# A change to a kernel

A Trainium2 kernel in raw Bass. Each change is traced through the code before it is run; then its result is given, and at the end why.

## The inputs

The reference program's inputs, by name, type and shape:

~~~text
L0_attn_hidden_states: float32 [2, 1024, 256]
L0_attn_Wqkv_w: float32 [4096, 256]
L0_attn_Wqkv_b: float32 [4096]
L0_attn_lambda_q1: float32 [128]
L0_attn_lambda_k1: float32 [128]
L0_attn_lambda_q2: float32 [128]
L0_attn_lambda_k2: float32 [128]
L0_attn_subln_w: float32 [256]
L0_attn_out_w: float32 [256, 2048]
L0_attn_out_b: float32 [256]
L0_ffn_W1: float32 [1024, 256]
L0_ffn_W2: float32 [256, 1024]
L0_ffn_W3: float32 [1024, 256]
L1_attn_Wq: float32 [256, 256]
L1_attn_bq: float32 [256]
L1_attn_Wk: float32 [256, 256]
L1_attn_bk: float32 [256]
L1_attn_Wv: float32 [256, 256]
L1_attn_bv: float32 [256]
L1_attn_Wo: float32 [256, 256]
L1_attn_bo: float32 [256]
L1_ffn_w12: float32 [8, 256, 256]
L1_ffn_w3: float32 [8, 256, 128]
L1_ffn_router_w: float32 [8, 256]
L1_ffn_expert_bias: float32 [8]
L1_ffn_sw1: float32 [1024, 256]
L1_ffn_sw2: float32 [1024, 256]
L1_ffn_sw3: float32 [256, 1024]
~~~

## The kernel

This version passes the check below. Parts that the changes do not touch are left out, as marked.

~~~python
from contextlib import ExitStack
import numpy as np
import concourse.bass as bass
from concourse import mybir
F32 = mybir.dt.float32
F32R = mybir.dt.float32r
BF16 = mybir.dt.bfloat16
ACT = mybir.ActivationFunctionType
ALU = mybir.AluOpType
AX = mybir.AxisListType
P = 128
B, T, HID = 2, 1024, 256
NT = T // P
KC = HID // P
HALF = 512
# ... lines 16 to 19 left out
E0 = 2 * D0
# ... lines 21 to 23 left out
UNITS0 = 12
# ... lines 25 to 30 left out
MAX_ROW = 32
SCALE1 = float(D1 ** -0.5)
CH_F0, CH_SHARED, CH_ROUTED = 8, 8, 8
EXPERTS = 8
CHUNKS = CH_F0 + CH_SHARED + CH_ROUTED
# ... lines 36 to 40 left out
def program(nc, d, ctx):
    def sem(name):
        return ctx.enter_context(nc.semaphore(name))
    def sb(name, shape, dt=F32, scope=ctx):
        return scope.enter_context(nc.sbuf_tensor(name, shape, dt))
    ps = [ctx.enter_context(nc.psum_tensor(f"ps{i}", [P, 2 * HALF], F32)) for i in range(4)]
    ring = [ps[0][:, 0:HALF], ps[0][:, HALF:], ps[1][:, 0:HALF], ps[1][:, HALF:]]
    xt_bank = [ps[2][:, 0:HALF], ps[2][:, HALF:], ps[3][:, 0:HALF], ps[3][:, HALF:]]
    X = sb("X", [P, NT, HID])
    XT_h = sb("XT_h", [P, KC, T], F32R)
    XT_l = sb("XT_l", [P, KC, T], F32R)
    ident = sb("ident", [P, P])
    ident_bf = sb("ident_bf", [P, P], BF16)
    mask_bf = sb("mask_bf", [P, P], BF16)
    rows_bc = sb("rows_bc", [P, 3, HID])
    subln = sb("subln", [P, KC])
    eps_col = sb("eps_col", [P, 1])
    bsel = sb("bsel", [P, 2])
    isum = sb("isum", [P, 32])
    rbias = sb("rbias", [P, EXPERTS])
    first = sb("first", [P, EXPERTS])
# ... lines 62 to 68 left out
    mv = sb("mv", [P, NT, 2])
    sd = sb("sd", [P, NT])
    rstd = sb("rstd", [P, NT])
    with ExitStack() as s:
        mask_raw = sb("mask_raw", [P, P], F32, s)
        lam_in = sb("lam_in", [P, 4, D0], F32, s)
        lam_prod = sb("lam_prod", [P, 2, D0], F32, s)
        lam_sum = sb("lam_sum", [P, 2], F32, s)
        lam_exp = sb("lam_exp", [P, 2], F32, s)
        hada_raw = sb("hada_raw", [P, P], F32, s)
        hada = sb("hada", [P, P], F32R, s)
        w2a = sb("w2a", [P, CH_F0, HID], F32, s)
        w2b = sb("w2b", [P, CH_F0, HID], F32, s)
        w2_h = sb("w2_h", [P, CH_F0, HID], F32R, s)
        w2_l = sb("w2_l", [P, CH_F0, HID], F32R, s)
    with ExitStack() as s:
        O = sb("O", [P, NT, HEADS0, E0], F32, s)
# ... lines 86 to 97 stand in the diff
            PT_l = sb("PT_l", [P, T], F32R, s2)
            sq_junk = ps[3][:, HALF:HALF + E0]
            nmax = sb("nmax", [P, 4, 2], F32, s2)
            lsum = sb("lsum", [P, 4, 2], F32, s2)
            rsum = sb("rsum", [P, 8, 2], F32, s2)
            mixc = sb("mixc", [P, 4], F32, s2)
        with ExitStack() as s2:
            Wo_raw = sb("Wo_raw", [P, 2 * HEADS0, HID], F32, s2)
            Wo_h = sb("Wo_h", [P, 2 * HEADS0, HID], F32R, s2)
            Wo_l = sb("Wo_l", [P, 2 * HEADS0, HID], F32R, s2)
            On = sb("On", [P, HEADS0, E0], F32, s2)
            OT_h = [sb(f"OT_h{i}", [P, 2 * HEADS0, P], F32R, s2) for i in range(2)]
            OT_l = [sb(f"OT_l{i}", [P, 2 * HEADS0, P], F32R, s2) for i in range(2)]
# ... lines 111 to 120 left out
    with ExitStack() as s:
# ... lines 122 to 133 left out
        tb = sb("tb", [P, NT, EXPERTS], F32, s)
        comb_oh = sb("comb_oh", [P, 2, NT, EXPERTS], F32, s)
# ... lines 136 to 141 stand in the diff
        V1 = sb("V1", [P, NT, HID], F32, s)
        Vs = sb("Vs", [P, NT, 4, 32], F32, s)
# ... lines 144 to 153 left out
        rsum1 = sb("rsum1", [P, NT], F32, s)
        OTs = sb("OTs", [P, T], F32, s)
# ... lines 156 to 161 stand in the diff
    wo_in = sem("wo_in")
    w2_out = sem("w2_out")
# ... lines 164 to 169 left out
    pre_dve = sem("pre_dve")
    pre_act = sem("pre_act")
    pre_pe = sem("pre_pe")
    pre_hi = sem("pre_hi")
    w2_ready = sem("w2_ready")
    z_done = sem("z_done")
    ln_st = sem("ln_st")
    ln_ag = sem("ln_ag")
    ln_sd = sem("ln_sd")
    ln_rs = sem("ln_rs")
    ln_done = sem("ln_done")
    xt_ps = sem("xt_ps")
    xt_hi = sem("xt_hi")
    xt_lo = sem("xt_lo")
    xb_done = sem("xb_done")
# ... lines 185 to 189 left out
    pj_dve = sem("pj_dve")
# ... lines 191 to 211 left out
    ot_ps = sem("ot_ps")
    ot_hi = sem("ot_hi")
# ... lines 214 to 219 stand in the diff
    up_mm = sem("up_mm")
    silu_done = sem("silu_done")
    gu_used = sem("gu_used")
# ... lines 223 to 225 left out
    down_mm = sem("down_mm")
# ... lines 227 to 232 left out
    rt_dve = sem("rt_dve")
    ct_ps = sem("ct_ps")
# ... lines 235 to 269 left out
    y1_mm = sem("y1_mm")
# ... lines 271 to 274 left out
    def tile(i, n=P):
        return slice(i * n, (i + 1) * n)
# ... lines 277 to 310 left out
        half = 0 if k < 4 else HALF
        return kb, max(half, kb * P), half + HALF
# ... lines 313 to 326 stand in the diff
            sp.dma_start(bva[:], d["bva"][g].partition_broadcast(P)).then_inc(wa_in, 16)
        def load_wb(g):
# ... lines 329 to 332 left out
        def load_chunk(b, c, j, down):
            cc = b * CHUNKS + c
# ... lines 335 to 347 stand in the diff
                sp.wait_ge(pj_dve, it * UNITS_IT + UNITS_IT)
                load_wa(g + 1)
# ... lines 350 to 352 left out
            with sp.Fori(0, CH_F0 // QUAD) as q:
                sp.wait_ge(z_done, LN_B * b + NT)
# ... lines 355 to 358 left out
            sp.wait_ge(z_done, LN_B * b + 2 * NT)
            load_bb(0)
            with sp.Fori(0, GROUPS1 - 1) as g:
# ... lines 362 to 364 left out
                sp.wait_ge(uk_full, 4 * it + 4)
                sp.wait_ge(uq_full, 4 * it + 4)
# ... lines 367 to 372 stand in the diff
                    sp.dma_start(d["combs"], combT[:]).then_inc(combt_out, 16)
                    sp.wait_ge(combt_out, 16 * b + 16)
                    for e in range(EXPERTS):
                        src = d["combs"].rearrange("(t e) p -> e t p", e=EXPERTS)[e]
                        sp.dma_start(comb_bc[:, e], src.partition_broadcast(P)).then_inc(comb_in, 16)
# ... lines 378 to 382 left out
            sp.wait_ge(ln_done, LN_B * b + LN_B)
            sp.dma_start(d["out"][b].rearrange("(t p) n -> p t n", p=P), X[:]).then_inc(out_done, 16)
        sp.wait_ge(out_done, 16 * B + 1)
    @block.tensor
    def _(pe):
# ... lines 388 to 400 stand in the diff
        def project0(it, u):
            if u == 0:
                pe.wait_ge(wa_lo, it + 1)
            if u < UNITS0:
# ... lines 405 to 407 left out
                for c in range(KC):
                    mm = pass3(pe, ring[u % 4], Wa_h[:, c, w], Wa_l[:, c, w], XT_h[:, c, n], XT_l[:, c, n],
                               c == 0, c == KC - 1)
            else:
                t, w = u - UNITS0, slice(UNITS0 // 2 * P, PROJ0)
# ... lines 413 to 418 left out
        def attn0_group(b, g, last):
            it = b * GROUPS0 + g
            def scores(n):
                h, i = n // NT, n % NT
                if n == 0:
                    pe.wait_ge(pj_dve, UNITS_IT * it + UNITS0)
# ... lines 425 to 471 left out
        def attn0_out(b):
            for i in range(NT + 1):
                if i < NT:
                    pe.wait_ge(on_done, NT * b + i + 1)
                    for q in range(4):
                        if i >= 1:
                            pe.wait_ge(ot_lo, 4 * NT * b + 4 * (i - 1) + q + 1)
# ... lines 479 to 482 left out
                if i >= 1:
                    t = i - 1
                    pe.wait_ge(ot_lo, 4 * NT * b + 4 * t + 4)
                    if t == 0:
                        pe.wait_ge(wo_lo, 4 * b + 4)
                    if t >= 2:
                        pe.wait_ge(z_done, LN_B * b + t - 1)
# ... lines 490 to 493 left out
                    mm.then_inc(y_mm, 1)
        def gate_up(b, c, j):
            cc = b * CHUNKS + c
            pe.wait_ge(fw_lo, cc + 3)
            for h in range(2):
                pe.wait_ge(gu_used, 2 * cc + h + 1)
                for k, ready in ((0, gate_mm), (1, up_mm)):
                    for kc in range(KC):
                        w, n = tile(k * KC + kc), tile(h, HALF)
                        mm = pass3(pe, ps[2 + h][:, tile(k, HALF)], Fw_h[j][:, w], Fw_l[j][:, w],
                                   XT_h[:, kc, n], XT_l[:, kc, n], kc == 0, kc == KC - 1)
                    mm.then_inc(ready, 1)
        def down(b, c, j):
            cc = b * CHUNKS + c
            w = slice(2 * KC * P, FFN_COLS)
            for t in range(NT):
                if t % 4 == 0:
# ... lines 511 to 516 stand in the diff
                for j in range(QUAD):
                    c = q * QUAD + (c0 + j)
                    if not (last and j == QUAD - 1):
                        gate_up(b, c + 1, (j + 1) % QUAD)
                    if j == 0:
                        pe.wait_ge(y_zero, 2 * b + layer + 1)
# ... lines 523 to 528 stand in the diff
            wait_xt(b, 2)
            for t in range(NT):
                if t >= 4:
                    pe.wait_ge(v1_done, NT * b + t - 3)
                for c in range(KC):
                    mm = pass3(pe, ring[t % 4][:, 0:HID], XT_h[:, c, tile(t)], XT_l[:, c, tile(t)], Wv_h[:, 0, c, :],
                               Wv_l[:, 0, c, :], c == 0, c == KC - 1)
                mm.then_inc(v1_mm, 1)
        def stack1(kind, p, h, it, heads_out):
# ... lines 538 to 546 left out
            bank = ps[3][:, HALF:] if kind == "uk" else ps[3][:, 0:HALF]
# ... lines 548 to 550 left out
        def score_piece(H, j, k):
# ... lines 552 to 556 left out
            bank = ps[0][:, tile(k % 2, HALF)]
# ... lines 558 to 567 left out
        def attn1_group(b, g, last):
            it = b * GROUPS1 + g
            def score_piece_t(H, j, k):
# ... lines 571 to 574 left out
                bank, base = ps[1][:, tile(k % 2, HALF)], z - HALF
# ... lines 576 to 624 left out
        def attn1_out(b):
# ... lines 626 to 632 left out
            for t in range(NT):
                pe.wait_ge(o1t_lo, 4 * b + t // 2 + 1)
                for c in range(KC):
                    mm = pass3(pe, ring[t // 2][:, tile(t % 2, HID)], O1T_h[:, c, tile(t)], O1T_l[:, c, tile(t)],
                               Wv_h[:, 1, c, :], Wv_l[:, 1, c, :], c == 0, c == KC - 1)
                mm.then_inc(y1_mm, 1)
        def router(b):
            pe.wait_ge(rw_lo, b + 1)
            wait_xt(b, 3)
            for h in range(2):
                for c in range(KC):
                    n = tile(h, HALF)
                    mm = pass3(pe, ps[0][:, n], Rw_h[:, c, :], Rw_l[:, c, :], XT_h[:, c, n], XT_l[:, c, n],
                               c == 0, c == KC - 1)
                mm.then_inc(lg_mm, 1)
            for t in range(NT):
                if t % 4 == 0:
# ... lines 650 to 667 stand in the diff
                attn0_group(b, g, False)
            attn0_group(b, GROUPS0 - 1, True)
# ... lines 670 to 692 left out
    def _(act):
        def x_parts(b, k):
            for j in range(NT // 2):
                act.wait_ge(xt_ps, LN_B // 2 * b + 4 * k + j + 1)
# ... lines 697 to 704 stand in the diff
            nc.scalar.mul(ba[:, 2:6], ba[:, 2:6], SCALE0)
            nc.scalar.mul(Wa_raw[:, :, q], Wa_raw[:, :, q], SCALE0).then_inc(wa_scaled, 1)
            act.wait_ge(wa_scaled, it + 1)
            nc.scalar.copy(Wa_h[:], Wa_raw[:]).then_inc(wa_hi, 1)
        def take0(it, u):
            if u < UNITS0:
                act.wait_ge(pj_mm, UNITS_IT * it + u + 1)
                dst = K_h[:, u // 2, tile(u % 2, HALF)] if u < 4 else \
                    Q_h[:, (u - 4) // 4, (u - 4) // 2 % 2, tile(u % 2, HALF)]
                nc.scalar.activation(dst, ring[u % 4], ACT.Identity, bias=ba[:, u // 2:u // 2 + 1]).then_inc(pj_hi, 1)
        def attn0_group(b, g, last):
            it = b * GROUPS0 + g
            def high(n):
                w = (n % NT + 1) * P
                act.wait_ge(pt_ps, STEPS0 * it + n + 1)
                nc.scalar.copy(PT_h[:, 0:w], ps[2][:, 0:w]).then_inc(pt_hi, 1)
# ... lines 721 to 725 left out
            for s in range(STEPS0):
# ... lines 727 to 733 left out
                if s < V_STEPS:
                    for t in (2 * s, 2 * s + 1):
                        act.wait_ge(pj_dve, UNITS_IT * it + UNITS0 + t + 1)
                        nc.scalar.copy(V_h[:, t, :], O[:, t, bass.ds(g * 2 + 1, 1), :]).then_inc(v_hi, 1)
# ... lines 738 to 752 left out
        def attn0_out(b):
            act.wait_ge(or_dve, 2 * b + 1)
            nc.scalar.activation(ssq[:], orstd[:], ACT.Sqrt).then_inc(or_act, 1)
# ... lines 756 to 758 left out
            for i in range(NT):
                for q in range(4):
                    act.wait_ge(ot_ps, 4 * NT * b + 4 * i + q + 1)
                    nc.scalar.copy(OT_h[i % 2][:, tile(q, 4), :],
                                   ring[q].rearrange("p (c n) -> p c n", c=4)).then_inc(ot_hi, 1)
        def ffn_split(b, c, j):
            cc = b * CHUNKS + c
            act.wait_ge(fw_in[j % 2], b * (CHUNKS * 16) + (c + (2 - j % 2)) * 16)
            nc.scalar.copy(Fw_h[j][:], Fw_raw[j % 2][:]).then_inc(fw_hi, 1)
        def ffn(b, c0, chunks, routed_from):
            def body(q, last, routed=False):
                for j in range(QUAD):
# ... lines 771 to 775 left out
                    for h in range(2):
                        act.wait_ge(gate_mm, 2 * cc + h + 1)
                        act.wait_ge(gu_used, 2 * cc + h + 1)
                        nc.scalar.activation(silu_g[h][:], ps[2 + h][:, 0:HALF], ACT.Silu).then_inc(silu_done, 1)
                        if routed:
                            act.wait_ge(hm_done, 2 * (b * EXPERTS + (c - (CH_F0 + CH_SHARED))) + h + 1)
                        else:
                            act.wait_ge(gu_used, 2 * cc + h + 3)
# ... lines 784 to 795 left out
        def stack1(kind, p, h, it):
            done = 4 * it + 2 * p + h
            if kind == "uq":
# ... lines 799 to 801 left out
                nc.scalar.activation(st_q[:], ps[3][:, 0:HALF], ACT.Identity, bias=bb[:, p:p + 1]).then_inc(uq_full, 1)
                act.wait_ge(uq_full, done + 1)
                nc.scalar.mul(neg_q[:], st_q[:], bsel[:, 0:1]).then_inc(uq_neg, 1)
            elif kind == "zk":
                act.wait_ge(uk_full, done + 1)
                nc.scalar.mul(neg_k[:], st_k[:], bsel[:, 1:2]).then_inc(uk_neg, 1)
        def max_rows(H, j, h):
            rows = slice(j % 2 * SLOT1 + MAX_ROW, j % 2 * SLOT1 + MAX_ROW + 2)
            act.wait_ge(nt_ps, 2 * H + h + 1)
            nc.scalar.copy(QS[rows, j, tile(h, HALF)], ps[3][rows, 0:HALF]).then_inc(n_done, 1)
        def attn1_group(b, g, last):
            it = b * GROUPS1 + g
            for j in range(4):
# ... lines 815 to 818 left out
                for kind, n in slot1(j, last):
                    if kind == "t":
# ... lines 821 to 824 left out
                        nc.scalar.activation(PT[:, n, a - (z - HALF):], ps[1][:, n % 2 * HALF + a - (z - HALF):(n % 2 + 1) * HALF],
                                             ACT.Exp, scale=SCALE1).then_inc(t_used, 1)
# ... lines 827 to 830 left out
                    elif kind == "c" and n == 0:
                        act.wait_ge(pv1_done, 3 * H + 1 + 3)
                        nc.scalar.copy(OTs[:, 0:HALF], ps[2][:, 0:HALF]).then_inc(ots_done[0], 1)
# ... lines 834 to 838 left out
        def router(b):
            act.wait_ge(rw_in, 16 * b + 16)
            nc.scalar.copy(Rw_h[:], Rw_raw[:]).then_inc(rw_hi, 1)
# ... lines 842 to 857 stand in the diff
            attn0_group(b, GROUPS0 - 1, True)
            attn0_out(b)
# ... lines 860 to 880 left out
    def _(dve):
        def x_parts(b, k):
            for j in range(NT // 2):
                dve.wait_ge(xt_hi, LN_B // 2 * b + 4 * k + j + 1)
                n = tile(j, 2 * P)
                nc.vector.tensor_tensor(XT_l[:, :, n], xt_bank[j].rearrange("p (c n) -> p c n", c=KC),
                                        XT_h[:, :, n].bitcast(F32), ALU.subtract).then_inc(xt_lo, 1)
        def residual(b, k, t, y):
            nc.vector.tensor_tensor(X[:, t, :], y, X[:, t, :], ALU.add).then_inc(z_done, 1)
# ... lines 890 to 906 stand in the diff
            at += (tile(u % 2, HALF),)
            dve.wait_ge(pj_hi, UNITS0 * it + u + 1)
            nc.vector.scalar_tensor_tensor(out=l[at], in0=ring[u % 4], scalar=ba[:, u // 2:u // 2 + 1],
                                           in1=h[at].bitcast(F32), op0=ALU.add,
                                           op1=ALU.subtract).then_inc(pj_dve, 1)
        def attn0_group(b, g, last):
            it = b * GROUPS0 + g
            def mix(n):
                dve.wait_ge(exp_done[1], STEPS0 * it + n + 1)
                nc.vector.reciprocal(rsum[:, n % 8, :], lsum[:, n % 4, :]).then_inc(rsum_ready, 1)
# ... lines 917 to 920 left out
            def low(n):
                w = (n % NT + 1) * P
                dve.wait_ge(pt_hi, STEPS0 * it + n + 1)
                nc.vector.tensor_tensor(PT_l[:, 0:w], ps[2][:, 0:w], PT_h[:, 0:w].bitcast(F32),
                                        ALU.subtract).then_inc(pt_lo, 1)
# ... lines 926 to 930 left out
            for s in range(STEPS0):
# ... lines 932 to 939 left out
                if s < V_STEPS:
                    for t in (2 * s, 2 * s + 1):
                        dve.wait_ge(pj_mm, UNITS_IT * it + UNITS0 + t + 1)
                        nc.vector.tensor_tensor(O[:, t, bass.ds(g * 2 + 1, 1), :],
                                                ring[t % 2 * 2 + 1][:, 0:E0].unsqueeze(1), bva[:].unsqueeze(1),
                                                ALU.add).then_inc(pj_dve, 1)
# ... lines 946 to 955 left out
        def attn0_out(b):
            dve.wait_ge(sq_done, STEPS0 * GROUPS0 * b + STEPS0 * GROUPS0 + 1)
            nc.vector.tensor_scalar(orstd[:], ssq[:], 1.0 / E0, EPS, ALU.mult, ALU.add).then_inc(or_dve, 1)
            dve.wait_ge(or_act, b + 1)
            nc.vector.reciprocal(orstd[:], ssq[:]).then_inc(or_dve, 1)
            dve.wait_ge(or_dve, 2 * b + 2)
            def normalise(i):
                if i >= 1:
                    dve.wait_ge(ot_ps, 4 * NT * b + 4 * i)
                for h in range(HEADS0):
                    ins = nc.vector.tensor_scalar(On[:, h, :], O[:, i, h, :], orstd[:, h * NT + i:h * NT + i + 1], None,
                                                  ALU.mult)
                ins.then_inc(on_done, 1)
            normalise(0)
            for q in range(4):
                dve.wait_ge(wo_hi, 4 * b + q + 1)
                n = tile(q, 4)
# ... lines 973 to 994 stand in the diff
                    dve.wait_ge(ct_copy, b + 1)
                for p in ps[0:2]:
                    last = nc.vector.memset(p[:], 0.0)
                last.then_inc(y_zero, 1)
            with dve.Fori(0, chunks // QUAD) as q:
                for j in range(QUAD):
                    c = q * QUAD + (c0 + j)
                    cc = b * CHUNKS + c
                    for h in range(2):
# ... lines 1004 to 1007 left out
                        nc.vector.tensor_tensor(Hf[j % 2][:, n], ps[2 + h][:, HALF:], silu_g[h][:],
                                                ALU.mult).then_inc(gu_used, 1)
                        if routed:
                            dve.wait_ge(gu_used, 2 * cc + h + 3)
                            dve.wait_ge(comb_in, EXPERTS * 16 * b + EXPERTS * 16)
                            nc.vector.tensor_tensor(Hf[j % 2][:, n], Hf[j % 2][:, n],
# ... lines 1014 to 1025 stand in the diff
                dve.wait_ge(bb_in, 32 * it + 32)
                dve.wait_ge(u_mm, 2 * done + 1)
                dve.wait_ge(ks_done, done + 1)
                nc.vector.scalar_tensor_tensor(out=st_k[:], in0=ps[3][:, HALF:], scalar=bb[:, 2 + p:3 + p],
                                               in1=alibi[:, p, n], op0=ALU.add, op1=ALU.add).then_inc(uk_full, 1)
            elif kind == "zq":
                dve.wait_ge(uq_neg, done + 1)
                for r in range(2):
                    rows = tile(r, SLOT1)
                    ins = nc.vector.tensor_tensor(QS[rows, 2 * p + r, n], st_q[rows, :], neg_q[rows, :].bitcast(F32), ALU.add)
                ins.then_inc(qs_done, 1)
        def row_max(H, k):
            i, a, z, _ = a_piece(k)
            dst = nmax1[:, i:i + 1] if i < 4 else nmax1_part[:, k % 2, i - 4:i - 3]
# ... lines 1040 to 1054 left out
            nc.vector.tensor_tensor(low, full, high.bitcast(F32), ALU.subtract).then_inc(nm_lo, 1)
        def attn1_group(b, g, last):
            it = b * GROUPS1 + g
            def output(H, j):
                o = ps[3][:, HALF:HALF + NT * 32].rearrange("p (t e) -> p t e", t=NT)
                dve.wait_ge(o_ps, H + 1)
                nc.vector.reciprocal(rsum1[:], o[:, :, D1]).then_inc(rs1_done, 1)
                dve.wait_ge(rs1_done, H + 1)
                nc.vector.tensor_tensor(O1[:, :, bass.ds(g * 4 * D1 + j * D1, D1)], o[:, :, 0:D1],
                                        rsum1[:].unsqueeze(2).to_broadcast([P, NT, D1]), ALU.mult).then_inc(o1_done, 1)
            for j in range(4):
                H = it * 4 + j
                for kind, n in slot1(j, last):
# ... lines 1068 to 1071 left out
                    elif kind == "c" and n == 1:
                        dve.wait_ge(pv1_done, 3 * H + 3 + 3)
                        nc.vector.tensor_copy(OTs[:, HALF:], ps[2][:, HALF:]).then_inc(ots_done[1], 1)
# ... lines 1075 to 1078 left out
        def attn1_out(b):
            for j in range(NT // 2):
                dve.wait_ge(o1t_hi, 4 * b + j + 1)
                n = tile(j, 2 * P)
# ... lines 1083 to 1094 stand in the diff
                nc.vector.tensor_copy(LG[:, tile(h, HALF)], ps[0][:, tile(h, HALF)]).then_inc(lg_copy, 1)
            dve.wait_ge(sig_exp, b + 1)
            done = [0]
            def then(ins):
                done[0] += 1
                ins.then_inc(rt_dve, 1)
                dve.wait_ge(rt_dve, R_B * b + done[0])
            def over_e(a):
                return a[:].unsqueeze(2).to_broadcast([P, NT, EXPERTS])
            def over_t(a):
                return a[:].unsqueeze(1).to_broadcast([P, NT, EXPERTS])
            def pick_first_best(vals, tmp, dst):
                then(nc.vector.tensor_reduce(tm[:], vals, AX.X, ALU.max))
# ... lines 1108 to 1110 left out
                then(nc.vector.tensor_tensor(dst, tmp, over_e(tm), ALU.is_equal))
            then(nc.vector.tensor_scalar(ta[:], ta[:], 1.0, None, ALU.add))
            then(nc.vector.reciprocal(sc[:], ta[:]))
            then(nc.vector.tensor_tensor(sel[:], sc[:], over_t(rbias), ALU.add))
            pick_first_best(sel[:], ta[:], oh)
            then(nc.vector.scalar_tensor_tensor(out=sel[:], in0=oh, scalar=-1e30, in1=sel[:], op0=ALU.mult,
                                                op1=ALU.add))
            pick_first_best(sel[:], ta[:], tb[:])
            then(nc.vector.tensor_tensor(oh, oh, tb[:], ALU.add))
            then(nc.vector.tensor_tensor(sc[:], sc[:], oh, ALU.mult))
            then(nc.vector.tensor_reduce(tm[:], sc[:], AX.X, ALU.add))
            then(nc.vector.tensor_scalar(tm[:], tm[:], 1e-9, None, ALU.add))
            then(nc.vector.reciprocal(tm[:], tm[:]))
            then(nc.vector.tensor_tensor(comb, sc[:], over_e(tm), ALU.mult))
# ... lines 1125 to 1150 stand in the diff
        dve.wait_ge(pre_dve, 14)
        with dve.Fori(0, B) as b:
# ... lines 1153 to 1167 stand in the diff
            nc.vector.memset(nmax1_cols[:].bitcast(F32), 0.0).then_inc(qs_zero, 1)
            for t in range(NT):
                dve.wait_ge(v1_mm, NT * b + t + 1)
                nc.vector.tensor_tensor(V1[:, t, :], ring[t % 4][:, 0:HID], rows_bc[:, 2, :], ALU.add).then_inc(v1_done, 1)
            nc.vector.memset(ps[2][:, 0:HALF], 0.0).then_inc(o_zero, 1)
# ... lines 1173 to 1177 left out
                    row_max(b * HEADS1, n)
            with dve.Fori(0, GROUPS1 - 1) as g:
# ... lines 1180 to 1192 stand in the diff
            return nc.gpsimd.tensor_tensor(dst, full, high.bitcast(F32), ALU.subtract)
        def split_wa(it):
            pool.wait_ge(wa_hi, it + 1)
            low(Wa_l[:], Wa_raw[:], Wa_h[:]).then_inc(wa_lo, 1)
# ... lines 1197 to 1202 stand in the diff
                        low(V_l[:, t, :].unsqueeze(1), O[:, t, bass.ds(g * 2 + 1, 1), :],
                            V_h[:, t, :].unsqueeze(1)).then_inc(v_lo, 1)
# ... lines 1205 to 1209 left out
                                        ALU.mult).then_inc(mix_scaled, 1)
                pool.wait_ge(mix_scaled, STEPS0 * it + n + 1)
# ... lines 1212 to 1220 stand in the diff
            pool.nop(nofuse=True)
            for q in range(4):
                for c in range(KC):
                    w = Wo_raw[:, tile(q, 4), :].rearrange("p (h c) n -> p c h n", c=KC)[:, c]
                    nc.gpsimd.tensor_scalar(w, w, subln[:, c:c + 1], 1.0, ALU.mult, ALU.mult).then_inc(wo_scaled, 1)
        def ffn(b, c0, chunks):
            def split(c, j):
                pool.wait_ge(fw_hi, b * CHUNKS + c + 1)
                low(Fw_l[j][:], Fw_raw[j % 2][:], Fw_h[j][:]).then_inc(fw_lo, 1)
            def body(q, last):
                for j in range(QUAD):
# ... lines 1232 to 1234 left out
                    for h in range(2):
                        n = tile(h, HALF)
                        pool.wait_ge(h_hi, 2 * (b * CHUNKS + c) + h + 1)
# ... lines 1238 to 1243 left out
        def stack1(p, h, it):
            pool.wait_ge(uk_neg, 4 * it + 2 * p + h + 1)
            nc.gpsimd.tensor_tensor(KS[:, p, tile(h, HALF)], st_k[:], neg_k[:].bitcast(F32), ALU.add).then_inc(ks_done, 1)
# ... lines 1247 to 1261 left out
        pool.sem_inc(gu_used, 2)
        pool.sem_inc(down_mm, 2)
# ... lines 1264 to 1267 left out
            pool.sem_inc(free, 1)
        pool.sem_inc(out_done, 1)
# ... lines 1270 to 1276 stand in the diff
            ffn(b, 0, CH_F0)
            pool.wait_ge(wv_hi, b + 1)
# ... lines 1279 to 1285 left out
                head_values(j, j * D1)
            with pool.Fori(0, GROUPS1 - 1) as g:
# ... lines 1288 to 1294 stand in the diff
            ffn(b, CH_F0, CH_SHARED + CH_ROUTED)
def kernel(**inputs):
# ... lines 1297 to 1300 left out
    def rows(w):
        return w.T.reshape(-1, P, w.shape[0]).transpose(1, 0, 2)
    w, bias = a["L0_attn_Wqkv_w"], a["L0_attn_Wqkv_b"]
    nq, nk = 2 * HEADS0 * D0, 2 * GROUPS0 * D0
    wa, ba, bva = [], [], []
    for g in [*range(GROUPS0), 0]:
        k, v = slice(nq + g * E0, nq + (g + 1) * E0), slice(nq + nk + g * E0, nq + nk + (g + 1) * E0)
# ... lines 1308 to 1314 left out
    for g in range(GROUPS1):
        cols, bcols = np.zeros((HID, 4 * P), f32), np.zeros((4 * P,), f32)
        for s, (wn, bn) in enumerate((("L1_attn_Wq", "L1_attn_bq"), ("L1_attn_Wk", "L1_attn_bk"))):
            for j in range(4):
                src = slice((4 * g + j) * D1, (4 * g + j + 1) * D1)
# ... lines 1320 to 1327 left out
    bsel = np.zeros((P, 2), f32)
# ... lines 1329 to 1349 left out
    hada = np.ones((1, 1), f32)
    while hada.shape[0] < P:
        hada = np.block([[hada, hada], [hada, -hada]])
    arrays = {
# ... lines 1354 to 1362 left out
        "isum": np.tile(np.eye(32, dtype=f32), (4, 1)),
# ... lines 1364 to 1374 left out
    d["combs"] = nc.dram_tensor("combs", (NT * EXPERTS, P), F32, kind="Internal").ap()
# ... lines 1376 to 1378 left out
~~~

## The check

Each version is built for the chip and then run in the instruction-level simulator with its race detector on. The run must end, and the outputs must be finite and agree with the reference within bounds. A version can fail by a data race, a semaphore race, a deadlock, NaN or inf, wrong values, a read of memory that it has not written, or a refusal by the build. The simulator fills memory that was never written with NaN and refuses most reads of bytes that still belong to an earlier tile.

## Change 1, to the kernel above

~~~diff
--- before.py
+++ after.py
@@ -86,12 +86,12 @@
         ssq = sb("ssq", [P, HEADS0 * NT], F32, s)
         orstd = sb("orstd", [P, HEADS0 * NT], F32, s)
         with ExitStack() as s2:
-            V_h = sb("V_h", [P, NT, E0], F32R, s2)
-            V_l = sb("V_l", [P, NT, E0], F32R, s2)
             K_h = sb("K_h", [P, 2, T], F32R, s2)
             K_l = sb("K_l", [P, 2, T], F32R, s2)
             Q_h = sb("Q_h", [P, 2, 2, T], F32R, s2)
             Q_l = sb("Q_l", [P, 2, 2, T], F32R, s2)
+            V_h = sb("V_h", [P, NT, E0], F32R, s2)
+            V_l = sb("V_l", [P, NT, E0], F32R, s2)
             E1 = [sb(f"E1_{i}", [P, T], F32, s2) for i in range(2)]
             E2 = [sb(f"E2_{i}", [P, T], F32, s2) for i in range(2)]
             PT_h = sb("PT_h", [P, T], F32R, s2)
@@ -136,6 +136,7 @@
         comb, oh = comb_oh[:, 0], comb_oh[:, 1]
         tm = sb("tm", [P, NT], F32, s)
         combT = sb("combT", [NT * EXPERTS, P], F32, s)
+        Xn = sb("Xn", [P, NT, HID], F32, s)
     with ExitStack() as s:
         bb = sb("bb", [P, 4], F32, s)
         alibi = sb("alibi", [P, 2, T], F32, s)
@@ -156,6 +157,7 @@
         O1 = sb("O1", [P, NT, HID], F32, s)
         O1T_h, O1T_l = QS[:, 0:KC], QS[:, KC:2 * KC]
     const_in = sem("const_in")
+    w2_in = sem("w2_in")
     x_in = sem("x_in")
     out_done = sem("out_done")
     wa_in = sem("wa_in")
@@ -214,6 +216,7 @@
     ot_lo = sem("ot_lo")
     y_mm = sem("y_mm")
     y_zero = sem("y_zero")
+    y_bank = sem("y_bank")
     fw_hi = sem("fw_hi")
     fw_lo = sem("fw_lo")
     gate_mm = sem("gate_mm")
@@ -313,14 +316,10 @@
     LN_B = 4 * NT
     UNITS_IT = UNITS0 + NT
     R_B = 20
+    CONSTS = 9
     block = ctx.enter_context(nc.Block())
     @block.sync
     def _(sp):
-        for t, src in ((ident, "ident"), (mask_raw, "mask"), (hada_raw, "hada"), (bsel, "bsel"), (isum, "isum"),
-                       (subln, "subln"), (w2a, "w2")):
-            sp.dma_start(t[:], d[src]).then_inc(const_in, 16)
-        for t, src in ((rows_bc, "rows"), (lam_in, "lam"), (rbias, "rbias"), (first, "first")):
-            sp.dma_start(t[:], d[src].partition_broadcast(P)).then_inc(const_in, 16)
         def load_wa(g):
             sp.dma_start(Wa_raw[:], d["wa"][g]).then_inc(wa_in, 16)
             sp.dma_start(ba[:], d["ba"][g]).then_inc(wa_in, 16)
@@ -335,13 +334,21 @@
             sp.wait_ge(fw_lo, cc + 1)
             sp.dma_start(Fw_raw[j % 2][:, 0:2 * KC * P], d["fa"][c]).then_inc(fw_in[j % 2], 16)
             sp.dma_start(Fw_raw[j % 2][:, 2 * KC * P:], down).then_inc(fw_in[j % 2], 16)
+        def load_x(b):
+            sp.dma_start(Xn[:], d["x"][b].rearrange("(t p) n -> p t n", p=P)).then_inc(x_in, 16)
+        sp.dma_start(w2a[:], d["w2"]).then_inc(w2_in, 16)
+        sp.dma_start(hada_raw[:], d["hada"]).then_inc(w2_in, 16)
+        load_x(0)
+        for t, src in ((ident, "ident"), (mask_raw, "mask"), (bsel, "bsel"), (isum, "isum"),
+                       (subln, "subln")):
+            sp.dma_start(t[:], d[src]).then_inc(const_in, 16)
+        for t, src in ((rows_bc, "rows"), (lam_in, "lam"), (rbias, "rbias"), (first, "first")):
+            sp.dma_start(t[:], d[src].partition_broadcast(P)).then_inc(const_in, 16)
         load_wa(0)
         sp.wait_ge(w2_ready, 4)
         sp.dma_start(d["w2s"].rearrange("c p n -> p c n"), w2b[:]).then_inc(w2_out, 16)
         sp.wait_ge(w2_out, 16)
         with sp.Fori(0, B) as b:
-            sp.wait_ge(out_done, 16 * b + 1)
-            sp.dma_start(X[:], d["x"][b].rearrange("(t p) n -> p t n", p=P)).then_inc(x_in, 16)
             with sp.Fori(0, GROUPS0) as g:
                 it = b * GROUPS0 + g
                 sp.wait_ge(wa_lo, it + 1)
@@ -367,6 +374,7 @@
                 load_bb(g + 1)
             sp.wait_ge(z_done, LN_B * b + 3 * NT)
             sp.dma_start(Rw_raw[:], d["rw"]).then_inc(rw_in, 16)
+            load_x(B - 1)
             for c in range(CH_SHARED):
                 if c == QUAD:
                     sp.wait_ge(ct_copy, b + 1)
@@ -388,13 +396,15 @@
         def transpose_x(b, k):
             for j in range(NT // 2):
                 if k == 0:
+                    pe.wait_ge(const_in, CONSTS * 16)
                     pe.wait_ge(x_in, 16 * b + 16)
+                    pe.wait_ge(gu_used, 2 * CHUNKS * b + 2)
                 else:
                     pe.wait_ge(ln_done, LN_B * b + NT * (k - 1) + 2 * j + 2)
                 for c in range(KC):
                     for r in range(2):
                         mm = nc.tensor.transpose(xt_bank[j][:, c * 2 * P + r * P:c * 2 * P + (r + 1) * P],
-                                                 X[:, 2 * j + r, tile(c)], ident[:])
+                                                 (X if k else Xn)[:, 2 * j + r, tile(c)], ident[:])
                 mm.then_inc(xt_ps, 1)
         def wait_xt(b, k):
             pe.wait_ge(xt_lo, LN_B // 2 * b + 4 * k + 4)
@@ -511,6 +521,8 @@
                     pe.wait_ge(h_lo, 2 * cc + t // 4 + 5)
                 mm = pass3(pe, ring[t // 2][:, tile(t % 2, HID)], H_h[j % 2][:, tile(t)], H_l[j % 2][:, tile(t)],
                            Fw_h[j][:, w], Fw_l[j][:, w], False, True, skip_group_check=True)
+                if t in (1, 3, 5):
+                    mm.then_inc(y_bank, 1)
             mm.then_inc(down_mm, 1)
         def ffn(b, layer, c0, chunks):
             def body(q, last):
@@ -523,6 +535,10 @@
                     down(b, c, j)
             wait_xt(b, 2 * layer + 1)
             gate_up(b, c0, 0)
+            if layer == 1:
+                pe.wait_ge(rt_dve, R_B * b + R_B)
+                nc.tensor.transpose(ps[0][:, 0:P], comb_oh[:].rearrange("p a t e -> p (a t e)"),
+                                    ident[:]).then_inc(ct_ps, 1)
             quads(pe, chunks // QUAD, body)
         def attn1_values(b):
             pe.wait_ge(wv_lo, b + 1)
@@ -650,18 +666,16 @@
                     pe.wait_ge(lg_copy, 2 * b + t // 4 + 1)
                 mm = nc.tensor.transpose(ps[1][:, tile(t)], LG[:, tile(t)], ident[:])
             mm.then_inc(lg_t, 1)
-            pe.wait_ge(rt_dve, R_B * b + R_B)
-            nc.tensor.transpose(ps[0][:, 0:P], comb_oh[:].rearrange("p a t e -> p (a t e)"),
-                                ident[:]).then_inc(ct_ps, 1)
-        pe.wait_ge(pre_dve, 13)
+        pe.wait_ge(pre_dve, 8)
         for q in range(4):
             n = tile(q, 2)
             nc.tensor.matmul(ring[q], hada[:], w2_h[:, n, :], start=True, stop=False)
             nc.tensor.matmul(ring[q], hada[:], w2_l[:, n, :], start=False, stop=True).then_inc(pre_pe, 1)
-        pe.wait_ge(w2_ready, 4)
         with pe.Fori(0, B) as b:
             transpose_x(b, 0)
             wait_xt(b, 0)
+            pe.wait_ge(w2_ready, 4)
+            pe.wait_ge(pre_dve, 13)
             for u in range(UNITS0):
                 project0(b * GROUPS0, u)
             with pe.Fori(0, GROUPS0 - 1) as g:
@@ -697,8 +711,9 @@
                 nc.scalar.activation(XT_h[:, :, tile(j, 2 * P)], xt_bank[j].rearrange("p (c n) -> p c n", c=KC),
                                      ACT.Copy).then_inc(xt_hi, 1)
         def ln_sqrt(b, k):
-            act.wait_ge(ln_ag, LN_B * b + NT * k + NT)
-            nc.scalar.activation(sd[:], mv[:, :, 1], ACT.Sqrt, bias=eps_col[:]).then_inc(ln_sd, 1)
+            for h in range(2):
+                act.wait_ge(ln_ag, LN_B * b + NT * k + 4 * h + 4)
+                nc.scalar.activation(sd[:, tile(h, 4)], mv[:, tile(h, 4), 1], ACT.Sqrt, bias=eps_col[:]).then_inc(ln_sd, 1)
         def split_wa(it):
             act.wait_ge(wa_in, 48 * it + 48)
             q = slice(2 * D0, UNITS0 // 2 * D0)
@@ -842,16 +857,18 @@
             act.wait_ge(lg_t, b + 1)
             nc.scalar.activation(ta[:], ps[1][:].rearrange("p (t n) -> p t n", t=NT)[:, :, 0:EXPERTS], ACT.Exp,
                                  scale=-1.0).then_inc(sig_exp, 1)
-        act.wait_ge(pre_dve, 6)
-        nc.scalar.activation(lam_exp[:], lam_sum[:], ACT.Exp).then_inc(pre_act, 1)
         for q in range(4):
             act.wait_ge(pre_pe, q + 1)
             nc.scalar.mul(w2b[:, tile(q, 2), :], ring[q].rearrange("p (c n) -> p c n", c=2),
                           float((CH_F0 * P) ** -0.5)).then_inc(w2_ready, 1)
         split_wa(0)
+        act.wait_ge(pre_dve, 13)
+        nc.scalar.activation(lam_exp[:], lam_sum[:], ACT.Exp).then_inc(pre_act, 1)
         with act.Fori(0, B) as b:
             x_parts(b, 0)
             for u in range(UNITS0):
+                if u == UNITS0 - 1:
+                    act.wait_ge(xb_done, 2 * b + 1)
                 take0(b * GROUPS0, u)
             with act.Fori(0, GROUPS0 - 1) as g:
                 attn0_group(b, g, False)
@@ -890,17 +907,32 @@
         def stats(b, k, t):
             dve.wait_ge(z_done, LN_B * b + NT * k + t + 1)
             nc.vector.bn_stats(st[:, t, :], X[:, t, :]).then_inc(ln_st, 1)
-        def layernorm(b, k):
-            dve.wait_ge(ln_st, LN_B * b + NT * k + NT)
+        def moments(b, k, h):
+            dve.wait_ge(ln_st, LN_B * b + NT * k + 4 * h + 4)
             dve.nop(nofuse=True)
-            for t in range(NT):
+            for t in range(4 * h, 4 * h + 4):
                 nc.vector.bn_aggr(mv[:, t, :], st[:, t, :]).then_inc(ln_ag, 1)
-            dve.wait_ge(ln_sd, 4 * b + k + 1)
-            nc.vector.reciprocal(rstd[:], sd[:]).then_inc(ln_rs, 1)
-            dve.wait_ge(ln_rs, 4 * b + k + 1)
-            for t in range(NT):
+        def layernorm(b, k, h):
+            n = 8 * b + 2 * k + h + 1
+            dve.wait_ge(ln_sd, n)
+            nc.vector.reciprocal(rstd[:, tile(h, 4)], sd[:, tile(h, 4)]).then_inc(ln_rs, 1)
+            dve.wait_ge(ln_rs, n)
+            for t in range(4 * h, 4 * h + 4):
                 nc.vector.tensor_scalar(X[:, t, :], X[:, t, :], mv[:, t, 0:1], rstd[:, t:t + 1], ALU.subtract,
                                         ALU.mult).then_inc(ln_done, 1)
+        def add_norm(b, k, wait_tile, y):
+            for t in range(NT):
+                wait_tile(t)
+                residual(b, k, t, y(t))
+                if t >= 1:
+                    stats(b, k, t - 1)
+                if t == 4:
+                    moments(b, k, 0)
+                if t == 5:
+                    layernorm(b, k, 0)
+            stats(b, k, NT - 1)
+            moments(b, k, 1)
+            layernorm(b, k, 1)
         def take0(it, u):
             h, l = (K_h, K_l) if u < 4 else (Q_h, Q_l)
             at = (slice(None), u // 2) if u < 4 else (slice(None), (u - 4) // 4, (u - 4) // 2 % 2)
@@ -973,22 +1005,18 @@
                 nc.vector.tensor_tensor(Wo_l[:, n, :], Wo_raw[:, n, :], Wo_h[:, n, :].bitcast(F32),
                                         ALU.subtract).then_inc(wo_lo, 1)
             dve.wait_ge(xb_done, 2 * b + 1)
-            for i in range(NT + 1):
-                if i < NT:
-                    for q in range(4):
-                        dve.wait_ge(ot_hi, 4 * NT * b + 4 * i + q + 1)
-                        n = tile(q, 4)
-                        nc.vector.tensor_tensor(OT_l[i % 2][:, n, :], ring[q].rearrange("p (c n) -> p c n", c=4),
-                                                OT_h[i % 2][:, n, :].bitcast(F32), ALU.subtract).then_inc(ot_lo, 1)
-                if i + 1 < NT:
-                    normalise(i + 1)
-                if i >= 1:
-                    t = i - 1
-                    dve.wait_ge(y_mm, NT * b + t + 1)
-                    residual(b, 0, t, ps[3][:, t % 2 * HALF:t % 2 * HALF + HID])
-                    if t >= 1:
-                        stats(b, 0, t - 1)
-            stats(b, 0, NT - 1)
+            def next_tile(t):
+                for i in (0, 1) if t == 0 else (t + 1,):
+                    if i < NT:
+                        for q in range(4):
+                            dve.wait_ge(ot_hi, 4 * NT * b + 4 * i + q + 1)
+                            n = tile(q, 4)
+                            nc.vector.tensor_tensor(OT_l[i % 2][:, n, :], ring[q].rearrange("p (c n) -> p c n", c=4),
+                                                    OT_h[i % 2][:, n, :].bitcast(F32), ALU.subtract).then_inc(ot_lo, 1)
+                    if i + 1 < NT:
+                        normalise(i + 1)
+                dve.wait_ge(y_mm, NT * b + t + 1)
+            add_norm(b, 0, next_tile, lambda t: ps[3][:, t % 2 * HALF:t % 2 * HALF + HID])
         def ffn(b, layer, c0, chunks, routed):
             if not routed:
                 if layer == 1:
@@ -1014,12 +1042,12 @@
                                                     comb_bc[:, bass.ds(q * QUAD + j, 1), tile(h, 4)]
                                                     .rearrange("p e t n -> p (e t n)"), ALU.mult).then_inc(hm_done, 1)
         def ffn_out(b, k, c_end):
-            dve.wait_ge(down_mm, b * CHUNKS + c_end + 2)
-            for t in range(NT):
-                residual(b, k, t, ring[t // 2][:, tile(t % 2, HID)])
-                if t >= 1:
-                    stats(b, k, t - 1)
-            stats(b, k, NT - 1)
+            def bank(t):
+                if t < 6:
+                    dve.wait_ge(y_bank, 3 * CHUNKS * b + 3 * c_end - 2 + t // 2)
+                else:
+                    dve.wait_ge(down_mm, b * CHUNKS + c_end + 2)
+            add_norm(b, k, bank, lambda t: ring[t // 2][:, tile(t % 2, HID)])
         def stack1(kind, p, h, it):
             done, n = 4 * it + 2 * p + h, tile(h, HALF)
             if kind == "uk":
@@ -1083,12 +1111,8 @@
                 nc.vector.tensor_tensor(O1T_l[:, :, n], xt_bank[j].rearrange("p (c n) -> p c n", c=KC),
                                         O1T_h[:, :, n].bitcast(F32), ALU.subtract).then_inc(o1t_lo, 1)
             dve.wait_ge(xb_done, 2 * b + 2)
-            for t in range(NT):
-                dve.wait_ge(y1_mm, NT * b + t // 2 * 2 + 2)
-                residual(b, 2, t, ring[t // 2][:, tile(t % 2, HID)])
-                if t >= 1:
-                    stats(b, 2, t - 1)
-            stats(b, 2, NT - 1)
+            add_norm(b, 2, lambda t: dve.wait_ge(y1_mm, NT * b + t // 2 * 2 + 2),
+                     lambda t: ring[t // 2][:, tile(t % 2, HID)])
         def router(b):
             for h in range(2):
                 dve.wait_ge(lg_mm, 2 * b + h + 1)
@@ -1125,26 +1149,27 @@
             assert done[0] == R_B
             dve.wait_ge(ct_ps, b + 1)
             nc.vector.tensor_copy(combT[:], ps[0][0:NT * EXPERTS, 0:P]).then_inc(ct_copy, 1)
-        dve.wait_ge(const_in, 176)
+        dve.wait_ge(w2_in, 32)
+        src, dst = w2a, w2b
+        for n, h in enumerate((1, 2, 4)):
+            v, o = (a[:].rearrange("p (g r h) n -> p g r (h n)", r=2, h=h) for a in (src, dst))
+            nc.vector.tensor_tensor(o[:, :, 0], v[:, :, 0], v[:, :, 1], ALU.add).then_inc(pre_dve, 1)
+            nc.vector.tensor_tensor(o[:, :, 1], v[:, :, 0], v[:, :, 1], ALU.subtract).then_inc(pre_dve, 1)
+            dve.wait_ge(pre_dve, 2 + 2 * n)
+            src, dst = dst, src
+        nc.vector.tensor_copy(hada[:], hada_raw[:]).then_inc(pre_dve, 1)
+        nc.vector.tensor_copy(w2_h[:], src[:]).then_inc(pre_hi, 1)
+        dve.wait_ge(pre_hi, 1)
+        nc.vector.tensor_tensor(w2_l[:], src[:], w2_h[:].bitcast(F32), ALU.subtract).then_inc(pre_dve, 1)
+        dve.wait_ge(const_in, CONSTS * 16)
         nc.vector.memset(eps_col[:], EPS).then_inc(pre_dve, 1)
         nc.vector.tensor_copy(ident_bf[:], ident[:]).then_inc(pre_dve, 1)
         nc.vector.tensor_copy(mask_bf[:], mask_raw[:]).then_inc(pre_dve, 1)
-        nc.vector.tensor_copy(hada[:], hada_raw[:]).then_inc(pre_dve, 1)
         for k in range(2):
             nc.vector.tensor_tensor_reduce(out=lam_prod[:, k, :], in0=lam_in[:, 2 * k, :], in1=lam_in[:, 2 * k + 1, :],
                                            scale=1.0, scalar=0.0, op0=ALU.mult, op1=ALU.add,
                                            accum_out=lam_sum[:, k:k + 1]).then_inc(pre_dve, 1)
         nc.vector.tensor_scalar(subln[:], subln[:], 1.0 - LAMBDA_INIT, None, ALU.mult)
-        src, dst = w2a, w2b
-        for n, h in enumerate((1, 2, 4)):
-            v, o = (a[:].rearrange("p (g r h) n -> p g r (h n)", r=2, h=h) for a in (src, dst))
-            nc.vector.tensor_tensor(o[:, :, 0], v[:, :, 0], v[:, :, 1], ALU.add).then_inc(pre_dve, 1)
-            nc.vector.tensor_tensor(o[:, :, 1], v[:, :, 0], v[:, :, 1], ALU.subtract).then_inc(pre_dve, 1)
-            dve.wait_ge(pre_dve, 8 + 2 * n)
-            src, dst = dst, src
-        nc.vector.tensor_copy(w2_h[:], src[:]).then_inc(pre_hi, 1)
-        dve.wait_ge(pre_hi, 1)
-        nc.vector.tensor_tensor(w2_l[:], src[:], w2_h[:].bitcast(F32), ALU.subtract).then_inc(pre_dve, 1)
         dve.wait_ge(pre_act, 1)
         nc.vector.scalar_tensor_tensor(out=neglam[:], in0=lam_exp[:, 1:2], scalar=-LAMBDA_INIT, in1=lam_exp[:, 0:1],
                                        op0=ALU.add, op1=ALU.subtract).then_inc(pre_dve, 1)
@@ -1153,15 +1178,14 @@
             x_parts(b, 0)
             for u in range(UNITS0):
                 take0(b * GROUPS0, u)
+            dve.wait_ge(w2_out, 16)
             with dve.Fori(0, GROUPS0 - 1) as g:
                 attn0_group(b, g, False)
             attn0_group(b, GROUPS0 - 1, True)
             attn0_out(b)
-            layernorm(b, 0)
             x_parts(b, 1)
             ffn(b, 0, 0, CH_F0, False)
             ffn_out(b, 1, CH_F0)
-            layernorm(b, 1)
             x_parts(b, 2)
             nc.vector.memset(Vs[:], 1.0).then_inc(qs_zero, 1)
             nc.vector.memset(QS[:].bitcast(F32), 0.0).then_inc(qs_zero, 1)
@@ -1180,13 +1204,11 @@
                 attn1_group(b, g, False)
             attn1_group(b, GROUPS1 - 1, True)
             attn1_out(b)
-            layernorm(b, 2)
             x_parts(b, 3)
             router(b)
             ffn(b, 1, CH_F0, CH_SHARED, False)
             ffn(b, 1, CH_F0 + CH_SHARED, CH_ROUTED, True)
             ffn_out(b, 3, CHUNKS)
-            layernorm(b, 3)
     @block.gpsimd
     def _(pool):
         def low(dst, full, high):
@@ -1197,6 +1219,8 @@
         def attn0_group(b, g):
             it = b * GROUPS0 + g
             for n in range(STEPS0):
+                if n == 0:
+                    pool.wait_ge(xb_done, 2 * b + 1)
                 if n < V_STEPS:
                     for t in (2 * n, 2 * n + 1):
                         pool.wait_ge(v_hi, NT * it + t + 1)
@@ -1212,9 +1236,8 @@
                 nc.gpsimd.tensor_tensor(e1, e1, e2, ALU.add).then_inc(p_ready, 1)
                 if n == NT:
                     split_wa(it + 1)
-        def add_bias(b, k, row):
-            pool.wait_ge(xt_ps, LN_B // 2 * b + 4 * k + 4)
-            nc.gpsimd.tensor_tensor(X[:], X[:], rows_bc[:, row, :].unsqueeze(1).to_broadcast([P, NT, HID]),
+        def add_bias(src, row):
+            nc.gpsimd.tensor_tensor(X[:], src[:], rows_bc[:, row, :].unsqueeze(1).to_broadcast([P, NT, HID]),
                                     ALU.add).then_inc(xb_done, 1)
         def attn0_out(b):
             pool.wait_ge(wo_in, 64 * b + 64)
@@ -1270,7 +1293,10 @@
         pool.sem_inc(sq_done, 1)
         split_wa(0)
         with pool.Fori(0, B) as b:
-            add_bias(b, 0, 0)
+            pool.wait_ge(const_in, CONSTS * 16)
+            pool.wait_ge(x_in, 16 * b + 16)
+            pool.wait_ge(out_done, 16 * b + 1)
+            add_bias(Xn, 0)
             with pool.Fori(0, GROUPS0) as g:
                 attn0_group(b, g)
             attn0_out(b)
@@ -1288,7 +1314,8 @@
                 attn1_group(b, g)
             for h in range(2):
                 stack1(1, h, b * GROUPS1 + (GROUPS1 - 1))
-            add_bias(b, 2, 1)
+            pool.wait_ge(xt_ps, LN_B // 2 * b + 12)
+            add_bias(X, 1)
             pool.wait_ge(rw_in, 16 * b + 16)
             pool.wait_ge(rw_hi, b + 1)
             low(Rw_l[:], Rw_raw[:], Rw_h[:]).then_inc(rw_lo, 1)
~~~

### Trace

1. Hunks in order.
- V_h and V_l move behind K and Q in the attention-0 scope.
- Xn (8 × 256 × 4 = 8192 bytes) is added at the end of the FFN scope.
- Semaphores w2_in and y_bank and the constant CONSTS = 9 are added.
- SP loads w2 and hada first, then x[0] into Xn; load_x(B - 1) sits after the Rw load, and the x load at the loop top goes.
- PE: transpose_x for k = 0 reads Xn with three waits; y_bank increments in down; the combT transpose moves from router into ffn; the preamble waits change.
- ACT: ln_sqrt in halves; lam_exp later; an xb_done wait at u = 11.
- DVE: moments, layernorm in halves, add_norm; next_tile; bank waits in ffn_out; preamble reorder; a w2_out wait.
- Pool: an xb_done wait at n = 0, add_bias(src, row), and start waits.

2. Preamble counts. DVE increments pre_dve six times in the butterflies (waits 2, 4, 6), then hada 7, w2_l 8, eps 9, ident_bf 10, mask_bf 11, lam 12 and 13, neglam 14. PE waits for 8, and w2_l follows `dve.wait_ge(pre_hi, 1)`, so hada, w2_h and w2_l are complete. ACT waits for 13 before reading lam_sum. w2_in receives two DMAs and is awaited at 32, the full count. const_in receives 5 + 4 = 9 DMAs, awaited at 144. All are full multiples, which the Trainium skill's DMA page requires before data counts as landed.

3. Is there a cycle in the preamble? ACT needs pre_pe (PE after pre_dve 8), wa_in 48 (SP issues load_wa(0) without waiting), then pre_dve 13, which needs only const_in. DVE then gets pre_act. No cycle. The subln scaling carries no increment, but neglam and its pre_dve increment follow it on the strictly FIFO DVE queue, and Pool reads subln only after attention work that depends on later DVE results.

4. Scratch against O. O is 8 × 8 × 256 × 4 = 65536 bytes if HEADS0 = 8 and E0 = 256, as the 16 Wo chunks imply, so the preamble scratch (about 37 KiB) lies under it. w2b is read by the w2s DMA. DVE's first O write is in attn0_group, and `dve.wait_ge(w2_out, 16)` stands before it. PE's reads of w2_h precede its projections, which precede pj_mm. Closed.

5. First use of ring. Preamble products sit in ring[0..3] until ACT scales them. PE now transposes x first, but into ps[2] and ps[3]. `pe.wait_ge(w2_ready, 4)` stands before project0. Closed.

6. Xn loads. load_x(0) takes x_in to 16. In b = 0 the second load takes it to 32, and b = 1 waits for 32. In b = 1 x[1] is loaded again (48) and no one reads it. That third load follows z_done ≥ 32 + 24, which follows DVE's wait for xb_done, hence Pool's read of Xn; the PE transposes were consumed earlier too. No wait can be met by a different load.
The second load in b = 0 also follows 24 residuals, so y1 is complete and O1T, PT, KS and V1 have been consumed.

7. Turn of batch, b = 1. PE waits for gu_used ≥ 2·24·1 + 2 = 50: 2 initial plus 48 from DVE, so the gate/up banks ps[2] and ps[3] have been read. ACT's silu reads came before DVE's product. ACT rewrites XT_h after PE's last gate_up, in PE order. project0 writes ring after wait_xt(b, 0), and xt_lo comes from DVE after its last ring residual. Pool writes X after out_done ≥ 17: the initial 1 plus 16 from the output DMA. DVE's first residual has `dve.wait_ge(xb_done, 2 * b + 1)`. Closed.

8. Who overwrites Xn before Pool has read it in b = 1? The attention-0 scope shares addresses: O, ssq, orstd to 66048, K_h and K_l to 82432, Q_h to 98816, Q_l to 115200, V_h and V_l to 131584. Guards: ACT waits for xb_done before u = 11. DVE's take0(11) waits for pj_hi 12, so it and every later DVE write follow. V_h is later on ACT, and V_l follows v_hi. So Xn is safe if it starts at or above 113152, the last tile of Q_l. Below that, DVE would write Q_l from u = 4 on unguarded.

9. Where does Xn start? The FFN tensors before it are mostly in left-out lines. A rough sum (Fw buffers 30720, silu, Hf, H_h and H_l 28672, comb_bc 32768, LG 4096, Rw 3072, small ones about 2 KiB) gives about 101 KiB in thousands, but the lists in lines 111 to 133 are unseen. The moved V and the guard at exactly u = 11 fit a start beyond Q_l's earlier tiles. The deciding lines are left out, so this stays open as a risk and is not a finding.

10. LayerNorm counts. ACT makes two ln_sd increments per k, and n = 8b + 2k + h + 1 matches (b = 1, k = 3, h = 1: 16). At t = 4, stats(3) has issued, and moments(0) waits for ln_st base + 4. For h = 1 it is base + 8, after stats(7). mv columns 0 to 3 reach ACT after ln_ag base + 4. The [P,1] scalars rstd are read after the ln_rs wait, which meets the warning about same-engine reads.

11. Can layernorm(b, 0, 0) at t = 5 deadlock? ACT reaches ln_sqrt only after all 32 OT_h copies, so PE must transpose i = 7. That needs on_done 8 and ot_lo 28. next_tile(5) handles i = 6: OT_l(6) makes ot_lo 28, then normalise(7) makes on_done 8, both before layernorm. PE's y(5) precedes that transpose and needs z_done 4, which is met. normalise(7) waits for ot_ps 28, from transpose i = 6, which needs ot_lo 24, given in next_tile(4). First trip: next_tile(0) does OT_l(0), normalise(1), OT_l(1), normalise(2), then y_mm 1. OT_l(2) comes after y_mm 1, so the slot is free. No cycle.

12. Early transposes. After k = 0, ln_done 2 and 4 let PE write ps[2] only. j = 2 needs ln_done 6, which follows all residuals out of ps[3]. PE has issued y(6) and y(7) before. For k = 1 and 2 the residuals read ps[0] and ps[1], separate banks.

13. y_bank. Three increments per chunk. c_end = 8, b = 0: 21 before the last chunk, waits 22, 23, 24 for ring[0..2]; ring[3] uses down_mm 10, which is 8 plus the initial 2. For b = 1, c_end = 24: 72 + 70 = 142, matching 72 + 69 + 1. Each bank is read after its second tile's matmul, while PE writes other banks.

14. combT transpose. gate_up(b, 8, 0) runs first, needing gu_used 17 and 18 (2 + 16 = 18 available) and fw_lo, whose path does not pass through ct_copy: SP waits for ct_copy only at c = QUAD. Then rt_dve R_B is awaited and ps[0] written; lg_copy had already drained it. DVE copies it and only then does `dve.wait_ge(ct_copy, b + 1)` precede the memset. y_zero precedes down. Closed.

15. Pool's add_bias(X, 1) waits for xt_ps 16b + 12, the same number as the old 4·2 + 4. Operands are SBUF fp32, legal for Pool. The transposes of Xn use fp32 with ident after const_in.

16. Weighing. Counts, banks and the new wait chains close. The riskiest new access is DVE's Q_l write against Pool's read of Xn, closed by `act.wait_ge(xb_done, 2 * b + 1)` for the last tile and beyond only; the exact offset is unseen. If it fails, a data race at the start of a batch is the likely form. The forecast is a pass.

Verdict before the run: it passes the check (chance of passing: 77 in 100).

### Result

The version passed the check.

## Why change 1 passed

A near version failed with a data race:

~~~text
RaceCondition: Single-core race (core 0)
WRITE(O) without proper synchronization with prior op READ(w2b) that updates w2_out to 16, but this WRITE only waited on w2_out >= 0. The prior op is SDMA packets on HWDGE queue of SP (qSPDynamicHW) engines 0,1,2,3,4,5,6,7,8,9,10,11,12,13,14,15 (#15 on engine 0).
Prior Instruction I-68 :  SP DMACopy wait:S[w2_ready]>=4 out=[dt.float32@w2s_set:[[256, 128], [32768, 8], [1, 256]]] in=[dt.float32@w2b_set:[[2048, 128], [256, 8], [1, 256]]] queue=qSPDynamicHW mode=Copy oob_is_err=True cce_op=AluOpType.bypass single_packet=False ant_dge_precooked=True  update:S[w2_out]+=16
[cut]
~~~

From that version to this one:

~~~diff
--- before.py
+++ after.py
@@ -1179,4 +1179,5 @@
             for u in range(UNITS0):
                 take0(b * GROUPS0, u)
+            dve.wait_ge(w2_out, 16)
             with dve.Fori(0, GROUPS0 - 1) as g:
                 attn0_group(b, g, False)
@@ -1219,4 +1220,6 @@
             it = b * GROUPS0 + g
             for n in range(STEPS0):
+                if n == 0:
+                    pool.wait_ge(xb_done, 2 * b + 1)
                 if n < V_STEPS:
                     for t in (2 * n, 2 * n + 1):
@@ -1295,5 +1298,4 @@
             pool.wait_ge(out_done, 16 * b + 1)
             add_bias(Xn, 0)
-            pool.wait_ge(xb_done, 2 * b + 1)
             with pool.Fori(0, GROUPS0) as g:
                 attn0_group(b, g)
~~~

The easiest place to break was the store of w2b to `w2s` against the first write of `O`, which reuses the preamble's SBUF bytes.

In the original kernel SP ran `sp.wait_ge(w2_out, 16)` before loading `X`. PE waited for `x_in`, and DVE's attention work followed PE's transposes, so every `O` write came after the store.

The change issues `load_x(0)` at the start of SP's stream, so `x_in` no longer implies `w2_out`. PE's `pe.wait_ge(w2_ready, 4)` shows only that w2b was filled, not that the DMA has read it.

The near version lacked `dve.wait_ge(w2_out, 16)`. Its message names WRITE(O) against the SP DMA's READ(w2b) with "only waited on w2_out >= 0". The writer is likely DVE's V addition into `O[:, t, ...]`, since the message as printed does not name it. The added wait stands between `take0` and `attn0_group`, before that write.

The rule comes from the message and from the skill's DMA page: only the full 16 increments show that a DMA has finished. The message pins this wait.

On a chip. No chip run of this version is shown, and a pass in the simulator leaves that open.

The trace in hindsight. The forecast was right. Step 4 decided it: it names w2b under `O`, the DMA that reads it, and `dve.wait_ge(w2_out, 16)` before DVE's first `O` write. Recounted, the scratch is 37,392 bytes and `O` 65,536.

Step 9 rested on left-out lines and a guess: "fit a start beyond Q_l's earlier tiles". Its own items sum to 99,328 bytes plus about 2 KiB, near 101,376, which is below 113,152 and inside Q_l (98,816 to 115,200). Tensors in the left-out lines must decide the offset. Step 16 ranked that doubt above the w2b hazard.

The pass settles it for the checker only: no unordered Xn access was reported. The exact offset stays unprinted. The counts in steps 2, 7, 11, 13 and 14 recompute correctly.

To carry over. When a load is moved ahead of a wait on a DMA's completion, list every engine that was ordered behind that wait through the load. Check that each later write over the DMA's source bytes still waits for the full count.
